# A change to a kernel

A Trainium2 kernel in raw Bass. Each change is traced through the code before it is run; then its result is given, and at the end why.

## The inputs

From the reference program:

~~~python
kernel_name = 'mk_vit_tower_d1_tok_img768_r4_a41bc5'
~~~

The reference program's inputs, by name, type and shape:

~~~text
x: float32 [16, 3, 96, 96]
L0_tok_conv_w: float32 [192, 3, 16, 16]
L0_tok_conv_b: float32 [192]
L0_tok_pos_table: float32 [1024, 192]
L0_attn_w_in: float32 [576, 192]
L0_attn_w_out: float32 [192, 192]
L0_ffn_Wg: float32 [128, 192]
L0_ffn_e_bias: float32 [128]
L0_ffn_W_gate_up: float32 [128, 192, 928]
L0_ffn_W_down: float32 [128, 464, 192]
L0_ffn_Wsg: float32 [192, 928]
L0_ffn_Wsu: float32 [192, 928]
L0_ffn_Wsd: float32 [928, 192]
~~~

## The kernel

This version passes the check below. Parts that the changes do not touch are left out, as marked.

~~~python
from contextlib import ExitStack
import numpy as np
import concourse.bass as bass
from concourse import mybir
F32 = mybir.dt.float32
BF16 = mybir.dt.bfloat16
I32 = mybir.dt.int32
U32 = mybir.dt.uint32
ALU = mybir.AluOpType
ACT = mybir.ActivationFunctionType
AX = mybir.AxisListType
RMAX = bass.bass_isa.ReduceOp.max
IMAGES, CHANNELS, SIDE, PATCH = 16, 3, 96, 16
GRID = SIDE // PATCH
SEQ = GRID * GRID
TOKENS = IMAGES * SEQ
PIXELS = CHANNELS * PATCH * PATCH
PIX_CHUNKS = PIXELS // 128
D = 192
HALF = D // 2
TABLE_SIDE = 32
TT = 96
NT = TOKENS // TT
PIECES = 3
HEADS, HD = 12, 16
HEADS_HALF = HEADS // 2
PAIRS = IMAGES // 2
SLOT = 64
ROW = HEADS * SEQ
REP = 3
GROUPS = HEADS // REP
E, TOPK, CAP, INNER = 128, 6, 192, 464
WIDE = 2 * INNER
DOWN_FULL = 3
DOWN_REST = INNER - DOWN_FULL * 128
KEPT_MAX = TOKENS * TOPK
XROWS = KEPT_MAX + TT
XCOLS = D + 2
ITEMS_MAX = E + KEPT_MAX // (TT + 1)
PASSES_MAX = ITEMS_MAX // 2 + 1
STEPS, LAG = 2 * NT, 2
RANKS_STEP, TABLES_STEP = 4, 6
POOL_STEPS = 7
TABLE = ITEMS_MAX + 7
RING = 4
NOWHERE = 65536.0
ROUTE_SCALE = 2.5
MAGIC = 12582912.0
QMAX = 127.0
TINY = 1e-8
EPS = 1e-5
C_IDENT = 0
C_BEFORE = 128
C_ONES = 256
C_POS = 384
C_COUNT = C_POS + TOKENS
C_HEADK = C_COUNT + TABLE
C_HEADV = C_HEADK + HEADS_HALF * SEQ
C_INDEX = C_HEADV + D
C_END = C_INDEX + 3
def constants():
# ... lines 62 to 69 left out
    for p in range(HALF):
        h = p // HD
        c[p, C_HEADK + h * SEQ:C_HEADK + (h + 1) * SEQ] = 1
    for p in range(REP * SEQ):
        for h in range(HEADS):
            if h % REP == p // SEQ:
                c[p, C_HEADV + h * HD:C_HEADV + (h + 1) * HD] = 1
    c[:, C_INDEX] = np.arange(128)
    c[:, C_INDEX + 2] = np.arange(128) + TOKENS
    return c
def table_steps():
    edges = np.arange(1.0 / TABLE_SIDE, 1.0, 1.0 / TABLE_SIDE, dtype=np.float32)
    at = np.arange(0.0, 1.0 - 1e-6, 1.0 / GRID, dtype=np.float32)
    return [int(v) for v in np.searchsorted(edges, at, side="right")]
def vit_tower(nc, patches, conv_w, conv_b, pos_table, w_in, w_out, w_gate, e_bias,
              w_gate_up, w_down, ws_gate, ws_up, ws_down, consts, out):
    steps = table_steps()
    x_rows = nc.dram_tensor("x_rows", [XROWS, XCOLS], F32).ap()
    sums = [nc.dram_tensor(name, [TOKENS + TT, D], F32).ap() for name in ("sums_even", "sums_odd")]
    with ExitStack() as ctx:
        def sem(name):
            return ctx.enter_context(nc.semaphore(name))
        def keep(name, shape, dt=F32):
            return ctx.enter_context(nc.sbuf_tensor(name, shape, dt))
        cst = keep("cst", [128, C_END])
        ident = cst[:, C_IDENT:C_IDENT + 128]
        before = cst[:, C_BEFORE:C_BEFORE + 128]
        ones = cst[:, C_ONES:C_ONES + 128]
        count = cst[:, C_COUNT:C_COUNT + TABLE]
        ident_b = keep("ident_b", [128, 128], BF16)
        before_b = keep("before_b", [128, 128], BF16)
        ones_b = keep("ones_b", [128, 128], BF16)
        h = keep("h", [TT, NT, D])
        wg = keep("wg", [HALF, 2, E])
        bias = keep("bias", [TT, E])
        sh_gu = keep("sh_gu", [HALF, 2, 2, WIDE])
        sh_d = keep("sh_d", [128, 2, DOWN_FULL + 1, D])
        stat = keep("stat", [TT, NT, 6])
        mv = keep("mv", [TT, NT, 2])
        nrm = keep("nrm", [TT, 4, NT])
        zrow = keep("zrow", [TT, XCOLS])
        am = keep("am", [128, 12])
        gm = keep("gm", [128, 12])
        sc = keep("sc", [128, 40])
        magic = keep("magic", [128, 1])
        ps = ctx.enter_context(nc.psum_tensor("ps", [128, 8, 512], F32))
        def bank_b(i, n):
            return ps[:, i, 0:n // 2].bitcast(BF16)
        with ExitStack() as part:
            def attn(name, shape, dt=F32):
                return part.enter_context(nc.sbuf_tensor(name, shape, dt))
            xp = attn("xp", [128, PIX_CHUNKS, TOKENS])
            cw = attn("cw", [128, PIX_CHUNKS, D])
            pos = attn("pos", [SEQ + 1, D])
            z = attn("z", [TT, NT, D])
            zT = attn("zT", [HALF, 2, TOKENS])
            wi = attn("wi", [HALF, 2, 3 * D])
            wi_q = attn("wi_q", [HALF, 2, 3 * D])
# ... lines 128 to 132 left out
            k_blk = attn("k_blk", [HALF, 2, IMAGES, HEADS_HALF * SEQ], BF16)
            v = attn("v", [REP * SEQ, IMAGES, D])
            v_blk = attn("v_blk", [REP * SEQ, IMAGES, D], BF16)
            s = attn("s", [128, PAIRS, ROW])
            row = attn("row", [128, 4, PAIRS * HEADS])
            a_q = attn("a_q", [128, PAIRS, ROW], BF16)
            aT = attn("aT", [REP * SEQ, PAIRS, GROUPS, 2, SLOT], BF16)
            headk_b = attn("headk_b", [HALF, HEADS_HALF * SEQ], BF16)
            c_t = attn("c_t", [128, PAIRS, D])
            c_q = attn("c_q", [128, PAIRS, D], BF16)
            cT = attn("cT", [HALF, 2, TOKENS], BF16)
            zq = qk[:, 0:2, :].rearrange("p a (b c) -> p (a b) c", c=D)
# ... lines 145 to 151 left out
        def moe(name, shape, dt=F32):
            return ctx.enter_context(nc.sbuf_tensor(name, shape, dt))
# ... lines 154 to 196 left out
        sh_y = moe("sh_y", [TT, NT, D])
        (WI_S, WI_I, WO_S, WO_I, Z_S, Z_I, Q_S, K_S, V_S, Q_I, K_I, V_I, S_U, S_S, S_I,
         A_S, A_I, C_U, C_S, C_I, Y_U, Y_S, Y_I, R_S, R_I, T0) = range(26)
        def col(i, p=128):
            return sc[0:p, i:i + 1]
        ld_conv, ld_pix, ld_const, ld_pos = sem("ld_conv"), [sem(f"ld_pix{i}") for i in range(PIECES)], sem("ld_const"), sem("ld_pos")
        ld_wi, ld_wo, ld_wg, ld_shared = sem("ld_wi"), sem("ld_wo"), sem("ld_wg"), sem("ld_shared")
        zeroed = sem("zeroed")
        rows_zeroed = sem("rows_zeroed")
        consts_b = sem("consts_b")
        conv_done, h_ready = sem("conv_done"), sem("h_ready")
        var_ready, std_ready = sem("var_ready"), sem("std_ready")
        zrep_ready = sem("zrep_ready")
        z_ready, zT_done, zT_ready = sem("z_ready"), sem("zT_done"), sem("zT_ready")
        amax, gmax = sem("amax"), sem("gmax")
        scaled = sem("scaled")
        wi_shift, wi_ready, wo_shift, wo_ready = sem("wi_shift"), sem("wi_ready"), sem("wo_shift"), sem("wo_ready")
        proj_done, proj_copied, proj_max = sem("proj_done"), sem("proj_copied"), sem("proj_max")
        qkv_shift, v_rounded, kblk_ready, vblk_ready, q_ready = sem("v_rounded"), sem("qkv_shift"), sem("kblk_ready"), sem("vblk_ready"), sem("q_ready")
        k_ready = sem("k_ready")
        s_done, s_copied, s_max = sem("s_done"), sem("s_copied"), sem("s_max")
        s_shift, s_diff, e_done, a_ready = sem("s_shift"), sem("s_diff"), sem("e_done"), sem("a_ready")
        aT_done, aT_ready, c_done, c_shift, c_ready = sem("aT_done"), sem("aT_ready"), sem("c_done"), sem("c_shift"), sem("c_ready")
        cT_done, cT_ready, y_done, y_shift = sem("cT_done"), sem("cT_ready"), sem("y_done"), sem("y_shift")
        zq_ready = sem("zq_ready")
        r_ready, mean_done, sq_ready, sq_done = sem("r_ready"), sem("mean_done"), sem("sq_ready"), sem("sq_done")
        rn_ready, rn_shift, z_shift = sem("rn_ready"), sem("rn_shift"), sem("z_shift")
        z2_ready, z2T_done, z2T_ready = sem("z2_ready"), sem("z2T_done"), sem("z2T_ready")
        logits_done, sig_ready = sem("logits_done"), sem("sig_ready")
        mask_ready, rank_done, kept_ready, base_done = sem("mask_ready"), sem("rank_done"), sem("kept_ready"), sem("base_done")
        tiles_ready, start_done, hot_ready, table_done = sem("tiles_ready"), sem("start_done"), sem("hot_ready"), sem("table_done")
        tables_ready, pairs_ready, scattered = sem("tables_ready"), sem("pairs_ready"), sem("scattered")
        place_ready, zcopy_ready = sem("place_ready"), sem("zcopy_ready")
        sh_gu_done, sh_silu, sh_u_ready, sh_in_ready = sem("sh_gu_done"), sem("sh_silu"), sem("sh_u_ready"), [sem("sh_in_by_pool"), sem("sh_in_by_dve")]
        sh_T_done, sh_T_ready, sh_y_done, sh_y_ready = sem("sh_T_done"), sem("sh_T_ready"), sem("sh_y_done"), sem("sh_y_ready")
        sums_ready, sums_stored = sem("sums_ready"), sem("sums_stored")
        gu_loaded, d_loaded, rest_loaded, weights_ready = sem("gu_loaded"), sem("d_loaded"), sem("rest_loaded"), sem("weights_ready")
        def both(name):
            return [sem(name + "_even"), sem(name + "_odd")]
# ... lines 236 to 244 left out
        def repeat_tokens(engine_copy, kc):
            return engine_copy(z_rep[:, kc, :, :].rearrange("p b (a k) -> p b a k", a=REP),
                               zT[:, kc, :].rearrange("p (b k) -> p b k", b=IMAGES).unsqueeze(2).to_broadcast([HALF, IMAGES, REP, SEQ]))
        def product_ready(n):
            return (sh_in_ready[0], n + 1) if n < POOL_STEPS else (sh_in_ready[1], n - POOL_STEPS + 1)
        block = ctx.enter_context(nc.Block())
        @block.sync
        def _(sp):
            sp.dma_start(cw[:], conv_w).then_inc(ld_conv, 16)
            for i in range(PIECES):
                piece = slice(i * TOKENS // PIECES, (i + 1) * TOKENS // PIECES)
                sp.dma_start(xp[:, :, piece], patches[:, :, piece]).then_inc(ld_pix[i], 16)
            sp.dma_start(wi[:], w_in).then_inc(ld_wi, 16)
            sp.dma_start(wo[:], w_out).then_inc(ld_wo, 16)
            sp.dma_start(cst[:, 0:C_POS], consts[:, 0:C_POS]).then_inc(ld_const, 16)
            sp.dma_start(cst[:, C_COUNT:C_END], consts[:, C_COUNT:C_END]).then_inc(ld_const, 16)
            for i in range(2):
                part = slice(i * INNER, (i + 1) * INNER)
                sp.dma_start(sh_gu[:, i, :, 0:INNER], ws_gate[:, part].rearrange("(c p) n -> p c n", p=HALF)).then_inc(ld_shared, 16)
                sp.dma_start(sh_gu[:, i, :, INNER:WIDE], ws_up[:, part].rearrange("(c p) n -> p c n", p=HALF)).then_inc(ld_shared, 16)
                full = ws_down[i * INNER:i * INNER + DOWN_FULL * 128, :]
                sp.dma_start(sh_d[:, i, 0:DOWN_FULL, :], full.rearrange("(c p) n -> p c n", p=128)).then_inc(ld_shared, 16)
                sp.dma_start(sh_d[0:DOWN_REST, i, DOWN_FULL, :], ws_down[i * INNER + DOWN_FULL * 128:(i + 1) * INNER, :]).then_inc(ld_shared, 16)
            sp.wait_ge(tables_ready, 1)
            sp.wait_ge(rows_zeroed, 16)
            n_used = sp.value_load(tab[0:1, 4, 1:2], min_val=1, max_val=E)
            with sp.Fori(0, n_used) as i:
                expert = sp.value_load(tab[0:1, 2, bass.ds(i, 1)], min_val=0, max_val=E - 1)
                free_at = sp.value_load(tab[0:1, 3, bass.ds(i, 1)], min_val=1, max_val=ITEMS_MAX + 2)
                sp.wait_ge(yy_done, free_at)
                sp.nop()
                slot = (i + 1) % RING
                sp.dma_start(r_gu[:, bass.ds(slot, 1), :].rearrange("p a (c n) -> p (a c) n", c=2),
                             w_gate_up[bass.ds(expert, 1)].rearrange("a (c p) n -> p (a c) n", p=HALF)).then_inc(gu_loaded, 16)
                sp.dma_start(r_d[:, bass.ds(slot, 1), 0:DOWN_FULL * D].rearrange("p a (c n) -> p (a c) n", n=D),
                             w_down[bass.ds(expert, 1), 0:DOWN_FULL * 128, :].rearrange("a (c p) n -> p (a c) n", p=128)).then_inc(d_loaded, 16)
                sp.dma_start(r_d[0:DOWN_REST, bass.ds(slot, 1), DOWN_FULL * D:(DOWN_FULL + 1) * D].rearrange("p a n -> p (a n)"),
                             w_down[bass.ds(expert, 1), DOWN_FULL * 128:INNER, :].rearrange("a p n -> p (a n)")).then_inc(rest_loaded, 16)
                sp.wait_ge(d_loaded, 16 * i + 16)
                sp.wait_ge(rest_loaded, 16 * i + 16)
                sp.wait_ge(gu_loaded, 16 * i + 16)
                sp.sem_inc(weights_ready, 1)
            passes = sp.value_load(tab[0:1, 4, 2:3], min_val=1, max_val=PASSES_MAX)
            evens = sp.value_load(tab[0:1, 4, 3:4], min_val=1, max_val=ITEMS_MAX // 2 + 1)
            for j in range(2):
                sp.wait_ge(y_added[j], 16 * (evens, passes)[j] + 16)
                sp.sem_inc(weights_ready, 1)
                sp.dma_start(last[:, j, :, :], sums[j][0:TOKENS, :].rearrange("(t p) d -> p t d", p=TT)).then_inc(last_loaded[j], 16)
            sp.wait_ge(last_added, 1)
            sp.wait_ge(x_loaded[1], 16 * passes + 16)
            sp.wait_ge(y_added[0], 16 * passes + 16)
            sp.sem_inc(weights_ready, 1)
            sp.dma_start(out.rearrange("(t p) d -> p t d", p=TT), last[:, 0, :, :]).then_inc(stored, 16)
            sp.wait_ge(stored, 16)
        @block.gpsimd
        def _(pool):
            pool.memset(am[:], 0.0).then_inc(zeroed, 1)
            pool.memset(magic[:], MAGIC).then_inc(zeroed, 1)
            pool.memset(q_q[:], 0.0).then_inc(zeroed, 1)
            pool.memset(aT[:], 0.0).then_inc(zeroed, 1)
            pool.memset(zrow[:], 0.0).then_inc(zeroed, 1)
            n = [0]
            def all_max(first, width=1):
                n[0] += 1
                pool.wait_ge(amax, n[0])
                pool.partition_all_reduce(gm[:, first:first + width], am[:, first:first + width], 128, RMAX).then_inc(gmax, 1)
            all_max(0)
            all_max(1)
            all_max(2)
            all_max(3, 3)
            pool.wait_ge(qkv_shift, 5)
            pool.wait_ge(ld_const, 32)
            pool.tensor_scalar(v[:], v[:], MAGIC, None, ALU.subtract).then_inc(v_rounded, 1)
            pool.wait_ge(v_rounded, 1)
            pool.tensor_tensor(v_blk[:], v[:], cst[0:REP * SEQ, C_HEADV:C_HEADV + D].unsqueeze(1).to_broadcast([REP * SEQ, IMAGES, D]),
                               ALU.mult).then_inc(vblk_ready, 1)
            all_max(6)
            all_max(7)
            all_max(8)
            all_max(9)
            all_max(10)
            pool.wait_ge(zeroed, 5)
            pool.dma_start(x_rows.rearrange("(a p) c -> p a c", p=TT),
                           zrow[:, :].unsqueeze(1).to_broadcast([TT, XROWS // TT, XCOLS])).then_inc(rows_zeroed, 16)
            pool.dma_start(sums[0][TOKENS:TOKENS + TT, :], zrow[:, 0:D]).then_inc(y_added[0], 16)
            pool.dma_start(sums[1].rearrange("(a p) d -> p a d", p=TT),
                           zrow[:, 0:D].unsqueeze(1).to_broadcast([TT, NT + 1, D])).then_inc(y_added[1], 16)
            def shared_product(n):
                pool.wait_ge(sh_silu, n + 1)
                pool.wait_ge(sh_u_ready, n + 1)
                if n >= LAG:
                    pool.wait_ge(sh_T_done, n - LAG + 1)
                pool.tensor_tensor(sh_i[:, n % LAG, :], sh_g[:, n % LAG, :], sh_u[:, n % LAG, :], ALU.mult).then_inc(sh_in_ready[0], 1)
            for n in range(POOL_STEPS - 1):
# ... lines 339 to 362 left out
        @block.scalar
        def _(act):
            act.dma_start(cst[0:SEQ + 1, C_POS:C_COUNT], consts[0:SEQ + 1, C_POS:C_COUNT]).then_inc(ld_pos, 16)
            for i in range(GRID):
                for a in range(2):
                    first = steps[i] * TABLE_SIDE + steps[3 * a]
                    step = steps[1] - steps[0]
                    act.dma_start(pos[GRID * i + 3 * a:GRID * i + 3 * a + 3, :],
                                  pos_table[first:first + 2 * step + 1:step, :]).then_inc(ld_pos, 16)
            act.dma_start(pos[SEQ:SEQ + 1, :], conv_b).then_inc(ld_pos, 16)
            act.dma_start(wg[:], w_gate).then_inc(ld_wg, 16)
            act.dma_start(bias[:], e_bias.partition_broadcast(TT)).then_inc(ld_wg, 16)
            act.wait_ge(zeroed, 2)
            act.wait_ge(scaled, 1)
            act.activation(wi_q[:], wi[:], ACT.Identity, bias=magic[0:HALF, :], scale=col(WI_I, HALF)).then_inc(wi_shift, 1)
            act.wait_ge(scaled, 2)
            act.activation(wo[:], wo[:], ACT.Identity, bias=magic[0:HALF, :], scale=col(WO_I, HALF)).then_inc(wo_shift, 1)
            for i in range(3):
                act.wait_ge(conv_done, i + 1)
                act.activation(h[:, 2 * i:2 * i + 2, :], ps[0:TT, i, 0:2 * D].rearrange("p (a c) -> p a c", a=2), ACT.Copy).then_inc(h_ready, 1)
            act.wait_ge(var_ready, 1)
            act.activation(nrm[:, 1, :], nrm[:, 0, :], ACT.Sqrt).then_inc(std_ready, 1)
            for g in range(4):
                half, kc = g // 2, g % 2
                act.wait_ge(zT_done, g + 1)
# ... lines 388 to 393 left out
                act.activation(qk[:, m, half * 288:(half + 1) * 288], ps[0:HALF, g, 0:288], ACT.Copy).then_inc(proj_copied, 1)
            for g in range(8):
                act.wait_ge(proj_done, 8 + g + 1)
                act.activation(v[:, 2 * g:2 * g + 2, :], ps[0:REP * SEQ, g, 0:2 * D].rearrange("p (a c) -> p a c", a=2), ACT.Copy).then_inc(proj_copied, 1)
            act.wait_ge(scaled, 4)
            for c in range(2):
                for first, inverse in ((2, K_I), (0, Q_I)):
                    act.activation(qk[:, first + c, :], qk[:, first + c, :], ACT.Identity, bias=magic[0:HALF, :], scale=col(inverse, HALF)).then_inc(qkv_shift, 1)
            act.activation(v[:, :, :], v[:, :, :], ACT.Identity, bias=magic[0:REP * SEQ, :], scale=col(V_I, REP * SEQ)).then_inc(qkv_shift, 1)
            for p in range(PAIRS):
                act.wait_ge(s_done, p + 1)
                act.activation(s[:, p, :], ps[:, p, 0:ROW], ACT.Copy).then_inc(s_copied, 1)
            act.wait_ge(scaled, 5)
            act.activation(row[:, 0, :], row[:, 0, :], ACT.Identity, bias=magic[:, :], scale=col(S_I)).then_inc(s_shift, 1)
            for p in range(PAIRS):
                act.activation(s[:, p, :], s[:, p, :], ACT.Identity, bias=magic[:, :], scale=col(S_I)).then_inc(s_shift, 1)
            for p in range(PAIRS):
                act.wait_ge(s_diff, p + 1)
                act.activation(s[:, p, :], s[:, p, :], ACT.Exp, scale=col(S_S)).then_inc(e_done, 1)
            for p in range(PAIRS):
                act.wait_ge(aT_done, p + 1)
                act.activation(aT[:, p, :, :, 0:SEQ],
                               bank_b(p % 4, 512)[0:REP * SEQ, :].rearrange("p (g i q) -> p g i q", g=GROUPS, i=2)[:, :, :, 0:SEQ],
                               ACT.Copy).then_inc(aT_ready, 1)
            act.wait_ge(scaled, 3)
            act.activation(zq, z[:, :, :], ACT.Identity, bias=magic[0:TT, :], scale=col(Z_I, TT)).then_inc(z_shift, 1)
            act.wait_ge(scaled, 7)
            for p in range(0, PAIRS, 2):
                act.activation(c_t[:, p:p + 2, :], ps[:, 4 + p // 2, 0:2 * D].rearrange("p (a c) -> p a c", a=2),
                               ACT.Identity, bias=magic[:, :], scale=col(C_I)).then_inc(c_shift, 1)
            for p in range(PAIRS):
                act.wait_ge(cT_done, p + 1)
                act.activation(cT[:, :, 2 * p * SEQ:2 * (p + 1) * SEQ].rearrange("p c (i q) -> p c i q", i=2),
                               bank_b(p % 4, 256)[0:HALF, :].rearrange("p (c i q) -> p c i q", c=2, i=2)[:, :, :, 0:SEQ],
                               ACT.Copy).then_inc(cT_ready, 1)
            act.wait_ge(scaled, 8)
            for i in range(3):
                act.activation(y_t[:, 2 * i:2 * i + 2, :], ps[0:TT, 4 + i, 0:2 * D].rearrange("p (a c) -> p a c", a=2),
                               ACT.Identity, bias=magic[0:TT, :], scale=col(Y_I, TT)).then_inc(y_shift, 1)
            act.wait_ge(sq_ready, 1)
            act.activation(sq, cen.rearrange("p (a b) c -> p a b c", b=2), ACT.Square).then_inc(sq_ready, 1)
            act.wait_ge(var_ready, 2)
            act.activation(bn[:, 1, :], bn[:, 0, :], ACT.Sqrt).then_inc(std_ready, 1)
            act.wait_ge(scaled, 9)
            act.activation(cen, cen, ACT.Identity, bias=magic[0:TT, :], scale=col(R_I, TT)).then_inc(rn_shift, 1)
            act.wait_ge(var_ready, 3)
            act.activation(nrm[:, 1, :], nrm[:, 0, :], ACT.Sqrt).then_inc(std_ready, 1)
            for g in range(4):
                half, kc = g // 2, g % 2
                act.wait_ge(z2T_done, g + 1)
                act.activation(z2T[:, kc, half * 288:(half + 1) * 288], ps[0:HALF, g, 0:288], ACT.Copy).then_inc(z2T_ready, 1)
            for i in range(2):
                n = 4 if i == 0 else 2
                act.wait_ge(logits_done, i + 1)
                act.activation(sig[:, 4 * i:4 * i + n, :], ps[0:TT, 4 + i, 0:n * E].rearrange("p (a c) -> p a c", a=n), ACT.Sigmoid).then_inc(sig_ready, 1)
# ... lines 449 to 493 left out
        def _(pe):
            pe.sem_inc(yy_done, 1)
            pe.wait_ge(ld_conv, 16)
            for t in range(NT):
# ... lines 498 to 505 left out
                if t % 2:
                    mm.then_inc(conv_done, 1)
            def turned(src, first_bank, ready, done):
                for g in range(4):
                    half, kc = g // 2, g % 2
                    pe.wait_ge(ready, 3 * half + 3)
                    for j in range(3):
                        mm = pe.transpose(ps[0:HALF, first_bank + g, j * TT:(j + 1) * TT],
                                          src[:, 3 * half + j, kc * HALF:(kc + 1) * HALF], ident[0:TT, 0:TT])
                    mm.then_inc(done, 1)
            pe.wait_ge(ld_const, 32)
# ... lines 517 to 545 left out
            pe.wait_ge(vblk_ready, 1)
            pe.wait_ge(s_copied, PAIRS)
            pe.wait_ge(consts_b, 3)
            for p in range(PAIRS + 1):
                if p < PAIRS:
                    pe.wait_ge(a_ready, p + 1)
                    if p >= 4:
                        pe.wait_ge(aT_ready, p - 3)
# ... lines 554 to 557 left out
                if p >= 1:
# ... lines 559 to 566 left out
                    mm.then_inc(c_done, 1)
            pe.wait_ge(aT_ready, PAIRS)
            for p in range(PAIRS):
                pe.wait_ge(c_ready, p // 2 + 1)
# ... lines 571 to 575 left out
                mm.then_inc(cT_done, 1)
            pe.wait_ge(cT_ready, PAIRS)
            pe.wait_ge(wo_ready, 1)
            for t in range(NT):
# ... lines 580 to 614 left out
            def shared_turn(n):
                pe.wait_ge(*product_ready(n))
                for c in range(DOWN_FULL + 1):
                    rows = 128 if c < DOWN_FULL else DOWN_REST
                    mm = pe.transpose(ps[0:rows, 2, c * TT:(c + 1) * TT], sh_i[:, n % LAG, c * 128:c * 128 + rows], ident[0:TT, 0:TT])
                mm.then_inc(sh_T_done, 1)
            def shared_down(n):
                t, half = n // 2, n % 2
                pe.wait_ge(sh_T_ready, 2 * n + 2)
                if half == 0 and t >= 1:
                    pe.wait_ge(sh_y_ready, t)
                for c in range(DOWN_FULL + 1):
                    rows = 128 if c < DOWN_FULL else DOWN_REST
                    mm = pe.matmul(ps[0:TT, 3, 0:D], sh_iT[0:rows, c, :], sh_d[0:rows, half, c, :],
                                   start=(half == 0 and c == 0), stop=(half == 1 and c == DOWN_FULL))
                mm.then_inc(sh_y_done, 1)
            def ranks():
                for t in range(NT):
                    pe.wait_ge(mask_ready, t + 1)
                    for j in range(t):
                        pe.matmul(ps[0:TT, 6 + t // 4, (t % 4) * E:(t % 4 + 1) * E], ones_b[0:TT, 0:TT], mask[:, j, :], start=(j == 0), stop=False)
                    pe.matmul(ps[0:TT, 6 + t // 4, (t % 4) * E:(t % 4 + 1) * E], before_b[0:TT, 0:TT], mask[:, t, :], start=(t == 0), stop=True)
                pe.wait_ge(sig_ready, 2)
                for t in range(NT):
                    mm = pe.matmul(ps[:, 5, 0:1], mask[:, t, :], ones_b[0:TT, 0:1], start=(t == 0), stop=(t == NT - 1))
                mm.then_inc(rank_done, 1)
            def bases():
                pe.wait_ge(kept_ready, 1)
                pe.matmul(ps[0:TT, 5, 128:256], kept_b[:, :], before_b[:, :], start=True, stop=True)
                pe.matmul(ps[:, 5, 256:260], before_b[:, :], ecol_b[:, :], start=True, stop=True).then_inc(base_done, 1)
            def tables():
                pe.wait_ge(hot_ready, 1)
                for dst, value in ((ps[0:1, 4, 0:TABLE], 0), (ps[0:1, 5, 0:TABLE], 1)):
                    for second in range(2):
                        pe.matmul(dst, ecol[:, 8 + 4 * second + value:9 + 4 * second + value], oh[:, second, :],
                                  start=(second == 0), stop=(second == 1))
                pe.matmul(ps[0:1, 5, 256:256 + TABLE], ecol[:, 10:11], oh[:, 2, :], start=True, stop=True)
                pe.matmul(ps[0:1, 4, 256:256 + TABLE], ecol[:, 11:12], oh[:, 3, :], start=True, stop=True)
                pe.matmul(ps[0:1, 6, 0:2], ones[:, 0:1], ecol[:, 4:6], start=True, stop=True)
                pe.matmul(ps[0:TT, 7, 0:TABLE], lim_col[:, 0, :], oh[:, 0, :], start=True, stop=False)
                pe.matmul(ps[0:TT, 7, 0:TABLE], lim_col[:, 1, :], oh[:, 1, :], start=False, stop=True).then_inc(table_done, 1)
# ... lines 656 to 675 left out
            def turn_x(j, done):
                for kc in range(2):
                    mm = pe.transpose(ps[0:HALF, 4, kc * TT:(kc + 1) * TT], xt[:, j, kc * HALF:(kc + 1) * HALF], ident[0:TT, 0:TT])
                mm.then_inc(done, 1)
# ... lines 680 to 682 left out
            with pe.Fori(0, passes) as i:
# ... lines 684 to 686 left out
                for j in range(2):
# ... lines 688 to 706 left out
                    if j == 0:
                        down = pe.value_load(tab[0:1, 5, bass.ds(2 * i, 1)], min_val=0, max_val=E)
                    else:
                        down = order[0]
                    wd = r_d[:, bass.ds(down % RING, 1), :].rearrange("p a n -> p (a n)")
                    pe.wait_ge(iT_ready[q], now)
                    pe.wait_ge(y_ready[j], now)
                    for c in range(DOWN_FULL + 1):
                        rows = 128 if c < DOWN_FULL else DOWN_REST
                        mm = pe.matmul(ps[0:TT, 3, 0:D], innerT[0:rows, c, :], wd[0:rows, c * D:(c + 1) * D],
                                       start=(c == 0), stop=(c == DOWN_FULL))
                    mm.then_inc(yy_done, 1)
        @block.vector
        def _(dve):
            chain = [0]
            def link(ins):
                chain[0] += 1
                ins.then_inc(dve_chain, 1)
                dve.wait_ge(dve_chain, chain[0])
            scales = [0]
            def scale(first, unit, size, inverse, n):
                scales[0] += 1
                dve.wait_ge(gmax, n)
                if unit is None:
                    link(dve.tensor_scalar(col(T0), gm[:, first:first + 1], TINY, None, ALU.max))
                else:
                    link(dve.tensor_scalar(col(T0), gm[:, first:first + 1], col(unit), TINY, ALU.mult, ALU.max))
                link(dve.tensor_scalar(col(size), col(T0), 1.0 / QMAX, None, ALU.mult))
                link(dve.reciprocal(col(inverse), col(size)))
                if unit is not None:
                    link(dve.tensor_tensor(col(inverse), col(inverse), col(unit), ALU.mult))
            def root(var, std, t1, t2, n):
                dve.wait_ge(std_ready, n)
                link(dve.reciprocal(t1, std))
                link(dve.scalar_tensor_tensor(t2, t1, -0.5, var, ALU.mult, ALU.mult))
                link(dve.tensor_tensor(t2, t2, t1, ALU.mult))
                link(dve.scalar_tensor_tensor(t2, t2, 1.5, t1, ALU.add, ALU.mult))
            dve.wait_ge(zeroed, 5)
            dve.wait_ge(ld_wi, 16)
            dve.tensor_reduce(am[0:HALF, 0:1], wi[:], AX.XY, ALU.max, apply_absolute_value=True).then_inc(amax, 1)
            dve.wait_ge(ld_wo, 16)
            dve.tensor_reduce(am[0:HALF, 1:2], wo[:], AX.XY, ALU.max, apply_absolute_value=True).then_inc(amax, 1)
            scale(0, None, WI_S, WI_I, 1)
            dve.sem_inc(scaled, 1)
            scale(1, None, WO_S, WO_I, 2)
            dve.sem_inc(scaled, 1)
            dve.wait_ge(wi_shift, 1)
            dve.tensor_scalar(wi_q[:], wi_q[:], MAGIC, None, ALU.subtract).then_inc(wi_ready, 1)
            dve.wait_ge(wo_shift, 1)
            dve.tensor_scalar(wo_q[:], wo[:], MAGIC, None, ALU.subtract).then_inc(wo_ready, 1)
            dve.wait_ge(ld_const, 32)
            dve.tensor_copy(ident_b[:], ident).then_inc(consts_b, 1)
# ... lines 759 to 761 left out
            def layer_norm(dst, ready, n):
                for t in range(NT):
                    ins = dve.bn_stats(stat[:, t, :], h[:, t, :])
                link(ins)
                for t in range(NT):
                    ins = dve.bn_aggr(mv[:, t, :], stat[:, t, :])
                link(ins)
                dve.tensor_scalar(nrm[:, 0, :], mv[:, :, 1], EPS, None, ALU.add).then_inc(var_ready, 1)
                root(nrm[:, 0, :], nrm[:, 1, :], nrm[:, 2, :], nrm[:, 3, :], n)
                for t in range(NT):
                    dve.tensor_scalar(dst[:, t, :], h[:, t, :], mv[:, t, 0:1], nrm[:, 3, t:t + 1], ALU.subtract, ALU.mult).then_inc(ready, 1)
            dve.wait_ge(h_ready, 3)
            layer_norm(z, z_ready, 1)
            dve.wait_ge(z_ready, NT)
            dve.tensor_reduce(am[0:TT, 2:3], z[:], AX.XY, ALU.max, apply_absolute_value=True).then_inc(amax, 1)
            scale(2, None, Z_S, Z_I, 3)
            dve.sem_inc(scaled, 1)
            dve.wait_ge(zT_ready, 4)
            repeat_tokens(dve.tensor_copy, 1).then_inc(zrep_ready, 1)
            for g in range(8):
                dve.wait_ge(proj_copied, g + 1)
                dve.tensor_reduce(row[0:HALF, 0, g:g + 1], qk[:, g // 2, (g % 2) * 288:(g % 2 + 1) * 288], AX.X, ALU.max, apply_absolute_value=True).then_inc(proj_max, 1)
            for g in range(8):
                dve.wait_ge(proj_copied, 8 + g + 1)
                dve.tensor_reduce(row[0:REP * SEQ, 0, 8 + g:9 + g], v[:, 2 * g:2 * g + 2, :], AX.XY, ALU.max, apply_absolute_value=True).then_inc(proj_max, 1)
            dve.wait_ge(proj_max, 16)
            dve.tensor_reduce(am[0:HALF, 3:5], row[0:HALF, 0, 0:8].rearrange("p (a b) -> p a b", a=2), AX.X, ALU.max)
            dve.tensor_reduce(am[0:REP * SEQ, 5:6], row[0:REP * SEQ, 0, 8:16], AX.X, ALU.max).then_inc(amax, 1)
            dve.wait_ge(gmax, 4)
            three = [sc[:, i:i + 3] for i in (T0, Q_S, Q_I)]
            link(dve.tensor_scalar(three[0], gm[:, 3:6], col(WI_S), TINY, ALU.mult, ALU.max))
            link(dve.tensor_scalar(three[1], three[0], 1.0 / QMAX, None, ALU.mult))
            dve.scalar_tensor_tensor(col(S_U), col(Q_S), 1.0 / float(np.sqrt(HD)), col(K_S), ALU.mult, ALU.mult)
            link(dve.reciprocal(three[2], three[1]))
            dve.tensor_scalar(three[2], three[2], col(WI_S), None, ALU.mult).then_inc(scaled, 1)
            for c in range(2):
                dve.wait_ge(qkv_shift, 2 * c + 1)
                link(dve.tensor_scalar(k_q[:, c, :], qk[:, 2 + c, :], MAGIC, None, ALU.subtract))
                dve.tensor_tensor(k_blk[:, c, :, :].rearrange("p b (h k) -> p b h k", h=HEADS_HALF),
                                  k_q[:, c, :].rearrange("p (b k) -> p b k", b=IMAGES).unsqueeze(2).to_broadcast([HALF, IMAGES, HEADS_HALF, SEQ]),
                                  headk_b[:].rearrange("p (h k) -> p h k", h=HEADS_HALF).unsqueeze(1).to_broadcast([HALF, IMAGES, HEADS_HALF, SEQ]),
                                  ALU.mult).then_inc(kblk_ready, 1)
                dve.wait_ge(qkv_shift, 2 * c + 2)
                dve.tensor_scalar(q_q[:, c, :, 0:SEQ], qk[:, c, :].rearrange("p (b s) -> p b s", s=SEQ),
                                  MAGIC, None, ALU.subtract).then_inc(q_ready, 1)
            for p in range(PAIRS):
                dve.wait_ge(s_copied, p + 1)
                src = s[:, p, :].rearrange("p (h k) -> p h k", h=HEADS)
                dve.tensor_reduce(row[:, 0, p * HEADS:(p + 1) * HEADS], src, AX.X, ALU.max)
                dve.tensor_reduce(row[:, 1, p * HEADS:(p + 1) * HEADS], src, AX.X, ALU.min).then_inc(s_max, 1)
            dve.wait_ge(s_max, PAIRS)
            dve.tensor_reduce(am[:, 6:7], row[:, 0:2, :], AX.XY, ALU.max, apply_absolute_value=True).then_inc(amax, 1)
            scale(6, S_U, S_S, S_I, 5)
            dve.sem_inc(scaled, 1)
            dve.wait_ge(s_shift, 1)
            heads = lambda x, i, p: x[:, i, p * HEADS:(p + 1) * HEADS].unsqueeze(2).to_broadcast([128, HEADS, SEQ])
            for p in range(PAIRS):
                dve.wait_ge(s_shift, p + 2)
                src = s[:, p, :].rearrange("p (h k) -> p h k", h=HEADS)
                dve.tensor_tensor(src, src, heads(row, 0, p), ALU.subtract).then_inc(s_diff, 1)
            for p in range(PAIRS):
                dve.wait_ge(e_done, p + 1)
                ins = dve.tensor_reduce(row[:, 2, p * HEADS:(p + 1) * HEADS], s[:, p, :].rearrange("p (h k) -> p h k", h=HEADS), AX.X, ALU.add)
            link(ins)
            link(dve.reciprocal(row[:, 3, :], row[:, 2, :]))
            dve.tensor_reduce(am[:, 7:8], row[:, 3, :], AX.X, ALU.max).then_inc(amax, 1)
            scale(7, None, A_S, A_I, 6)
            link(dve.tensor_scalar(row[:, 2, :], row[:, 3, :], col(A_I), None, ALU.mult))
            for p in range(PAIRS):
                src = s[:, p, :].rearrange("p (h k) -> p h k", h=HEADS)
                link(dve.tensor_tensor(src, src, heads(row, 2, p), ALU.mult))
                dve.tensor_scalar(a_q[:, p, :], s[:, p, :], MAGIC, MAGIC, ALU.add, ALU.subtract).then_inc(a_ready, 1)
            dve.sem_inc(scaled, 1)
            link(dve.tensor_tensor(col(C_U), col(A_S), col(V_S), ALU.mult))
            for p in range(0, PAIRS, 2):
                dve.wait_ge(c_done, p + 2)
                ins = dve.tensor_reduce(row[:, 0, p // 2:p // 2 + 1], ps[:, 4 + p // 2, 0:2 * D], AX.X, ALU.max, apply_absolute_value=True)
            link(ins)
            dve.tensor_reduce(am[:, 8:9], row[:, 0, 0:4], AX.X, ALU.max).then_inc(amax, 1)
            scale(8, C_U, C_S, C_I, 7)
            link(dve.tensor_tensor(col(Y_U), col(C_S), col(WO_S), ALU.mult))
            dve.sem_inc(scaled, 1)
            for p in range(0, PAIRS, 2):
                dve.wait_ge(c_shift, p // 2 + 1)
                dve.tensor_scalar(c_q[:, p:p + 2, :], c_t[:, p:p + 2, :], MAGIC, None, ALU.subtract).then_inc(c_ready, 1)
            dve.wait_ge(z_shift, 1)
            dve.tensor_scalar(zq, zq, MAGIC, col(Z_S, TT), ALU.subtract, ALU.mult).then_inc(zq_ready, 1)
            for i in range(3):
                dve.wait_ge(y_done, i + 1)
                ins = dve.tensor_reduce(row[0:TT, 1, i:i + 1], ps[0:TT, 4 + i, 0:2 * D], AX.X, ALU.max, apply_absolute_value=True)
            link(ins)
            dve.tensor_reduce(am[0:TT, 9:10], row[0:TT, 1, 0:3], AX.X, ALU.max).then_inc(amax, 1)
            scale(9, Y_U, Y_S, Y_I, 8)
            dve.sem_inc(scaled, 1)
            dve.wait_ge(y_shift, 3)
            link(dve.tensor_scalar(y_t, y_t, MAGIC, col(Y_S, TT), ALU.subtract, ALU.mult))
            dve.wait_ge(zq_ready, 1)
            dve.tensor_tensor(r, y_t, zq, ALU.add).then_inc(r_ready, 1)
            dve.wait_ge(mean_done, 1)
            link(dve.tensor_scalar(bn[:, 0, :], ps[0:TT, 7, 0:D], 1.0 / TOKENS, None, ALU.mult))
            dve.wait_ge(r_ready, 1)
            dve.tensor_tensor(cen, r, bn[:, 0, :].unsqueeze(1).to_broadcast([TT, NT, D]), ALU.subtract).then_inc(sq_ready, 1)
            dve.wait_ge(sq_done, 1)
            dve.tensor_scalar(bn[:, 0, :], ps[0:TT, 7, D:2 * D], 1.0 / TOKENS, EPS, ALU.mult, ALU.add).then_inc(var_ready, 1)
            root(bn[:, 0, :], bn[:, 1, :], bn2[:, 0, :], bn2[:, 1, :], 2)
            link(dve.tensor_tensor(cen, cen, bn2[:, 1, :].unsqueeze(1).to_broadcast([TT, NT, D]), ALU.mult))
            dve.tensor_reduce(am[0:TT, 10:11], cen, AX.XY, ALU.max, apply_absolute_value=True).then_inc(amax, 1)
            scale(10, None, R_S, R_I, 9)
            dve.sem_inc(scaled, 1)
            dve.wait_ge(rn_shift, 1)
            link(dve.tensor_scalar(y_t, cen, MAGIC, col(R_S, TT), ALU.subtract, ALU.mult))
            link(dve.tensor_tensor(h[:], h[:], y_t, ALU.add))
            layer_norm(z2, z2_ready, 3)
            def shared_product(n):
                dve.wait_ge(sh_silu, n + 1)
                dve.wait_ge(sh_gu_done, 2 * n + 2)
                dve.wait_ge(sh_T_done, n - LAG + 1)
                dve.tensor_tensor(sh_i[:, n % LAG, :], sh_g[:, n % LAG, :], ps[0:TT, 1, 0:INNER], ALU.mult).then_inc(sh_in_ready[1], 1)
            dve.wait_ge(ld_wg, 32)
            dve.tensor_copy(count_b[:], count[0:TT, 0:E])
            for i in range(2):
                first, n = (0, 4) if i == 0 else (4, 2)
                tiles = range(first, first + n)
                some = slice(first, first + n)
                dve.wait_ge(sig_ready, i + 1)
                link(dve.tensor_tensor(choice[:, some, :], sig[:, some, :],
                                       bias[:].unsqueeze(1).to_broadcast([TT, n, E]), ALU.add))
                for t in tiles:
                    ins = dve.max(top[:, t, :], choice[:, t, :])
                link(ins)
                for t in tiles:
                    ins = dve.max_index(topi[:, t, :], top[:, t, :], choice[:, t, :])
                link(ins)
                link(dve.tensor_copy(topb[:, some, :], topi[:, some, 0:TOPK]))
                for t in tiles:
                    link(dve.tensor_tensor(eq[:, t, :, :], count_b[:].unsqueeze(1).to_broadcast([TT, TOPK, E]),
                                           topb[:, t, :].unsqueeze(2).to_broadcast([TT, TOPK, E]), ALU.is_equal))
                    dve.tensor_reduce(late[:, t, :], eq[:, t, :, :].rearrange("p k e -> p e k"), AX.X, ALU.add).then_inc(place_ready, 1)
                dve.wait_ge(place_ready, first + n)
                dve.tensor_copy(mask[:, some, :], late[:, some, :]).then_inc(mask_ready, n)
            def chosen(slot, values):
                return dve.tensor_tensor(pick[:, slot, :, :], eq[:, t, :, :],
                                         values[:, t, :].unsqueeze(1).to_broadcast([TT, TOPK, E]), ALU.mult)
            for t in range(NT):
                ins = chosen(0, sig)
                if t >= 1:
                    ins = chosen(1, place)
                link(ins)
                if t >= 1:
                    dve.tensor_reduce(dest[:, t, :], pick[:, 1, :, :], AX.X, ALU.add)
# ... lines 912 to 915 left out
                dve.tensor_scalar(pairs[:, t, :, D], weight[:, t, :], wsum[:, 2, t:t + 1], ROUTE_SCALE, ALU.mult, ALU.mult)
                dve.tensor_scalar(pairs[:, t, :, D + 1], cst[0:TT, C_INDEX:C_INDEX + 1].to_broadcast([TT, TOPK]), float(t * TT), None, ALU.add)
                if t == 0:
                    dve.wait_ge(rank_done, 1)
# ... lines 920 to 923 left out
                    dve.tensor_copy(ecol_b[:, :], ecol[:, 0:4])
                    dve.tensor_copy(kept_b[:, :], ecol[:, 0:1].to_broadcast([128, TT])).then_inc(kept_ready, 1)
                    for i in range(2):
                        n = 4 if i == 0 else 2
                        rank = ps[0:TT, 6 + i, 0:n * E].rearrange("p (a e) -> p a e", a=n)
                        ins = dve.tensor_scalar(late[:, 4 * i:4 * i + n, :], rank, float(CAP), NOWHERE, ALU.is_ge, ALU.mult)
# ... lines 930 to 941 left out
                if t == 0:
# ... lines 943 to 958 left out
                    dve.tensor_copy(lim_col[:, 0, :], ecol[:, 0:1].to_broadcast([128, TT]))
                    dve.tensor_copy(lim_col[:, 1, :], ecol[:, 15:16].to_broadcast([128, TT])).then_inc(hot_ready, 1)
                if t == 3:
                    dve.wait_ge(table_done, 1)
# ... lines 963 to 987 left out
            dve.wait_ge(first_x, 16)
            dve.tensor_tensor(cur[:, 0, :], xt[:, 0, D:D + 2], no_and_dummy, ALU.subtract).then_inc(noted[0], 1)
            dve.wait_ge(tables_ready, 1)
            dve.sem_inc(y_ready[0], 1)
# ... lines 992 to 994 left out
            with dve.Fori(0, passes) as i:
# ... lines 996 to 998 left out
                for j in range(2):
# ... lines 1000 to 1012 left out
                    dve.wait_ge(inner_ready[q], now)
                    dve.tensor_tensor(cur[:, q, :], xt[:, q, D:D + 2], no_and_dummy, ALU.subtract).then_inc(noted[q], 1)
                    dve.wait_ge(yy_done, 2 * i + (j + 2))
                    dve.wait_ge(goal_ready[q], soon)
# ... lines 1017 to 1020 left out
_NAMES = ["patches", "conv_w", "conv_b", "pos_table", "w_in", "w_out", "w_gate", "e_bias",
          "w_gate_up", "w_down", "ws_gate", "ws_up", "ws_down", "consts"]
def kernel(x, L0_tok_conv_w, L0_tok_conv_b, L0_tok_pos_table, L0_attn_w_in, L0_attn_w_out, L0_ffn_Wg,
# ... lines 1024 to 1026 left out
    def halves(w):
        return np.ascontiguousarray(np.asarray(w).T.reshape(2, HALF, -1).transpose(1, 0, 2))
# ... lines 1029 to 1040 left out
    for name, a in zip(_NAMES, values):
        arrays[f"in_{name}"] = np.ascontiguousarray(a)
        args.append(nc.dram_tensor(f"in_{name}", a.shape, mybir.dt.from_np(a.dtype), kind="ExternalInput").ap())
    out = nc.dram_tensor("out_h", (IMAGES, SEQ, D), F32, kind="ExternalOutput").ap()
# ... lines 1045 to 1048 left out
~~~

## The check

Each version is built for the chip and then run in the instruction-level simulator with its race detector on. The run must end, and the outputs must be finite and agree with the reference within bounds. A version can fail by a data race, a semaphore race, a deadlock, NaN or inf, wrong values, a read of memory that it has not written, or a refusal by the build. The simulator fills memory that was never written with NaN and refuses most reads of bytes that still belong to an earlier tile.

## Change 1, to the kernel above

~~~diff
--- before.py
+++ after.py
@@ -25,6 +25,7 @@
 HEADS, HD = 12, 16
 HEADS_HALF = HEADS // 2
 PAIRS = IMAGES // 2
+DVE_PAIRS, POOL_PAIRS = 2, 3
 SLOT = 64
 ROW = HEADS * SEQ
 REP = 3
@@ -112,6 +113,8 @@
         gm = keep("gm", [128, 12])
         sc = keep("sc", [128, 40])
         magic = keep("magic", [128, 1])
+        minus_magic = keep("minus_magic", [128, 1])
+        spare = keep("spare", [1, 1])
         ps = ctx.enter_context(nc.psum_tensor("ps", [128, 8, 512], F32))
         def bank_b(i, n):
             return ps[:, i, 0:n // 2].bitcast(BF16)
@@ -216,6 +219,7 @@
         k_ready = sem("k_ready")
         s_done, s_copied, s_max = sem("s_done"), sem("s_copied"), sem("s_max")
         s_shift, s_diff, e_done, a_ready = sem("s_shift"), sem("s_diff"), sem("e_done"), sem("a_ready")
+        a_scaled, factor_ready, a_by_pool = sem("a_scaled"), sem("factor_ready"), sem("a_by_pool")
         aT_done, aT_ready, c_done, c_shift, c_ready = sem("aT_done"), sem("aT_ready"), sem("c_done"), sem("c_shift"), sem("c_ready")
         cT_done, cT_ready, y_done, y_shift = sem("cT_done"), sem("cT_ready"), sem("y_done"), sem("y_shift")
         zq_ready = sem("zq_ready")
@@ -300,6 +304,7 @@
         def _(pool):
             pool.memset(am[:], 0.0).then_inc(zeroed, 1)
             pool.memset(magic[:], MAGIC).then_inc(zeroed, 1)
+            pool.memset(minus_magic[:], -MAGIC).then_inc(zeroed, 1)
             pool.memset(q_q[:], 0.0).then_inc(zeroed, 1)
             pool.memset(aT[:], 0.0).then_inc(zeroed, 1)
             pool.memset(zrow[:], 0.0).then_inc(zeroed, 1)
@@ -312,18 +317,20 @@
             all_max(1)
             all_max(2)
             all_max(3, 3)
-            pool.wait_ge(qkv_shift, 5)
+            all_max(6)
             pool.wait_ge(ld_const, 32)
-            pool.tensor_scalar(v[:], v[:], MAGIC, None, ALU.subtract).then_inc(v_rounded, 1)
             pool.wait_ge(v_rounded, 1)
             pool.tensor_tensor(v_blk[:], v[:], cst[0:REP * SEQ, C_HEADV:C_HEADV + D].unsqueeze(1).to_broadcast([REP * SEQ, IMAGES, D]),
                                ALU.mult).then_inc(vblk_ready, 1)
-            all_max(6)
             all_max(7)
+            for p in range(PAIRS - POOL_PAIRS, PAIRS):
+                pool.wait_ge(factor_ready, 1)
+                src = s[:, p, :].rearrange("p (h k) -> p h k", h=HEADS)
+                pool.tensor_tensor(src, src, row[:, 2, p * HEADS:(p + 1) * HEADS].unsqueeze(2).to_broadcast([128, HEADS, SEQ]), ALU.mult).then_inc(a_by_pool, 1)
             all_max(8)
             all_max(9)
             all_max(10)
-            pool.wait_ge(zeroed, 5)
+            pool.wait_ge(zeroed, 6)
             pool.dma_start(x_rows.rearrange("(a p) c -> p a c", p=TT),
                            zrow[:, :].unsqueeze(1).to_broadcast([TT, XROWS // TT, XCOLS])).then_inc(rows_zeroed, 16)
             pool.dma_start(sums[0][TOKENS:TOKENS + TT, :], zrow[:, 0:D]).then_inc(y_added[0], 16)
@@ -372,7 +379,7 @@
             act.dma_start(pos[SEQ:SEQ + 1, :], conv_b).then_inc(ld_pos, 16)
             act.dma_start(wg[:], w_gate).then_inc(ld_wg, 16)
             act.dma_start(bias[:], e_bias.partition_broadcast(TT)).then_inc(ld_wg, 16)
-            act.wait_ge(zeroed, 2)
+            act.wait_ge(zeroed, 6)
             act.wait_ge(scaled, 1)
             act.activation(wi_q[:], wi[:], ACT.Identity, bias=magic[0:HALF, :], scale=col(WI_I, HALF)).then_inc(wi_shift, 1)
             act.wait_ge(scaled, 2)
@@ -403,9 +410,13 @@
             for p in range(PAIRS):
                 act.wait_ge(s_done, p + 1)
                 act.activation(s[:, p, :], ps[:, p, 0:ROW], ACT.Copy).then_inc(s_copied, 1)
+            act.wait_ge(qkv_shift, 5)
+            act.activation(v[:, :, :], v[:, :, :], ACT.Identity, bias=minus_magic[0:REP * SEQ, :]).then_inc(v_rounded, 1)
+            act.activation(spare[:], zrow[0:1, 0:1], ACT.Exp)
             act.wait_ge(scaled, 5)
-            act.activation(row[:, 0, :], row[:, 0, :], ACT.Identity, bias=magic[:, :], scale=col(S_I)).then_inc(s_shift, 1)
-            for p in range(PAIRS):
+            first = DVE_PAIRS * HEADS
+            act.activation(row[:, 0, first:], row[:, 0, first:], ACT.Identity, bias=magic[:, :], scale=col(S_I)).then_inc(s_shift, 1)
+            for p in range(DVE_PAIRS, PAIRS):
                 act.activation(s[:, p, :], s[:, p, :], ACT.Identity, bias=magic[:, :], scale=col(S_I)).then_inc(s_shift, 1)
             for p in range(PAIRS):
                 act.wait_ge(s_diff, p + 1)
@@ -430,6 +441,7 @@
             for i in range(3):
                 act.activation(y_t[:, 2 * i:2 * i + 2, :], ps[0:TT, 4 + i, 0:2 * D].rearrange("p (a c) -> p a c", a=2),
                                ACT.Identity, bias=magic[0:TT, :], scale=col(Y_I, TT)).then_inc(y_shift, 1)
+            act.activation(spare[:], zrow[0:1, 0:1], ACT.Sqrt)
             act.wait_ge(sq_ready, 1)
             act.activation(sq, cen.rearrange("p (a b) c -> p a b c", b=2), ACT.Square).then_inc(sq_ready, 1)
             act.wait_ge(var_ready, 2)
@@ -741,7 +753,7 @@
                 link(dve.scalar_tensor_tensor(t2, t1, -0.5, var, ALU.mult, ALU.mult))
                 link(dve.tensor_tensor(t2, t2, t1, ALU.mult))
                 link(dve.scalar_tensor_tensor(t2, t2, 1.5, t1, ALU.add, ALU.mult))
-            dve.wait_ge(zeroed, 5)
+            dve.wait_ge(zeroed, 6)
             dve.wait_ge(ld_wi, 16)
             dve.tensor_reduce(am[0:HALF, 0:1], wi[:], AX.XY, ALU.max, apply_absolute_value=True).then_inc(amax, 1)
             dve.wait_ge(ld_wo, 16)
@@ -813,10 +825,13 @@
             dve.tensor_reduce(am[:, 6:7], row[:, 0:2, :], AX.XY, ALU.max, apply_absolute_value=True).then_inc(amax, 1)
             scale(6, S_U, S_S, S_I, 5)
             dve.sem_inc(scaled, 1)
-            dve.wait_ge(s_shift, 1)
             heads = lambda x, i, p: x[:, i, p * HEADS:(p + 1) * HEADS].unsqueeze(2).to_broadcast([128, HEADS, SEQ])
+            first = DVE_PAIRS * HEADS
+            dve.tensor_scalar(row[:, 0, 0:first], row[:, 0, 0:first], col(S_I), MAGIC, ALU.mult, ALU.add)
+            link(dve.tensor_scalar(s[:, 0:DVE_PAIRS, :], s[:, 0:DVE_PAIRS, :], col(S_I), MAGIC, ALU.mult, ALU.add))
             for p in range(PAIRS):
-                dve.wait_ge(s_shift, p + 2)
+                if p >= DVE_PAIRS:
+                    dve.wait_ge(s_shift, p - DVE_PAIRS + 2)
                 src = s[:, p, :].rearrange("p (h k) -> p h k", h=HEADS)
                 dve.tensor_tensor(src, src, heads(row, 0, p), ALU.subtract).then_inc(s_diff, 1)
             for p in range(PAIRS):
@@ -826,11 +841,22 @@
             link(dve.reciprocal(row[:, 3, :], row[:, 2, :]))
             dve.tensor_reduce(am[:, 7:8], row[:, 3, :], AX.X, ALU.max).then_inc(amax, 1)
             scale(7, None, A_S, A_I, 6)
-            link(dve.tensor_scalar(row[:, 2, :], row[:, 3, :], col(A_I), None, ALU.mult))
-            for p in range(PAIRS):
-                src = s[:, p, :].rearrange("p (h k) -> p h k", h=HEADS)
-                link(dve.tensor_tensor(src, src, heads(row, 2, p), ALU.mult))
-                dve.tensor_scalar(a_q[:, p, :], s[:, p, :], MAGIC, MAGIC, ALU.add, ALU.subtract).then_inc(a_ready, 1)
+            dve.tensor_scalar(row[:, 2, :], row[:, 3, :], col(A_I), None, ALU.mult).then_inc(factor_ready, 1)
+            dve.wait_ge(factor_ready, 1)
+            for p in range(PAIRS + 1):
+                if p < PAIRS - POOL_PAIRS:
+                    src = s[:, p, :].rearrange("p (h k) -> p h k", h=HEADS)
+                    ins = dve.tensor_tensor(src, src, heads(row, 2, p), ALU.mult)
+                    if p == 0:
+                        link(ins)
+                    else:
+                        ins.then_inc(a_scaled, 1)
+                if p >= 1:
+                    if p - 1 >= PAIRS - POOL_PAIRS:
+                        dve.wait_ge(a_by_pool, p - PAIRS + POOL_PAIRS)
+                    elif p >= 2:
+                        dve.wait_ge(a_scaled, p - 1)
+                    dve.tensor_scalar(a_q[:, p - 1, :], s[:, p - 1, :], MAGIC, MAGIC, ALU.add, ALU.subtract).then_inc(a_ready, 1)
             dve.sem_inc(scaled, 1)
             link(dve.tensor_tensor(col(C_U), col(A_S), col(V_S), ALU.mult))
             for p in range(0, PAIRS, 2):
~~~

### Trace

1. The diff, in order.
- Constants: `DVE_PAIRS, POOL_PAIRS = 2, 3`.
- SBUF: `minus_magic` [128,1] and `spare` [1,1], fp32.
- Semaphores: `a_scaled`, `factor_ready`, `a_by_pool`.
- Pool start: a sixth memset counted on `zeroed`.
- Pool middle: `all_max(6)` moves ahead of the `v_blk` product, the rounding of `v` and its `qkv_shift` wait leave, three in-place products on `s` pairs 5 to 7 join, and the last wait becomes `zeroed` 6.
- Scalar: `zeroed` 6, rounding of `v`, an Exp and a Sqrt into `spare`, and the shift of `row`/`s` only from pair 2.
- Vector: `zeroed` 6, its own shift of pairs 0 and 1, and the scaling of `s` pipelined and shared with Pool.

2. `zeroed`. Pool now issues memsets of `am`, `magic`, `minus_magic`, `q_q`, `aT` and `zrow`, which is six increments. The printed waits are all 6 (Scalar, Vector, Pool). No memset waits for anything, so Scalar waiting longer cannot form a cycle. `minus_magic` and `zrow` are written before Scalar reads them. The count closes at 6.

3. Pool's `all_max` numbering. The calls are 0, 1, 2, (3,3), 6, 7, 8, 9, 10, so n runs 1 to 9. The Vector calls `scale(6,...,5)` and `scale(7,...,6)` expect `gmax` 5 and 6 for columns 6 and 7. Moving the `v_blk` product between those two calls leaves the numbers intact.

4. Can the later `v_blk` make a cycle? Pool waits `amax` 5, which Vector gives after `s_copied` 8. Scalar makes those copies from `s_done`. PE's printed `pe.wait_ge(vblk_ready, 1)` stands directly ahead of the `s_copied` wait and the `a_ready` loop. The matmuls that raise `s_done` are in the left-out lines before it; the printed order puts no `vblk_ready` wait ahead of them. Scalar then issues the `v` rounding before `act.wait_ge(scaled, 5)`, so `v_rounded` does not depend on Pool reaching anything later. Pool makes `v_blk`, then serves `all_max(7)`. No cycle is found.

5. The `v` rounding. Scalar's five `qkv_shift` increments are four for `qk` and one for `v`; `act.wait_ge(qkv_shift, 5)` therefore means that the in-place shift of `v` has completed. The new activation computes v·1 + (−MAGIC); the skill's ScalarE page gives scale and bias as one fused fp32 operation, and subtracting MAGIC from a shifted integer is exact. Its `bias=minus_magic[0:REP * SEQ, :]` covers 108 partitions, matching `v`. Pool reads after `v_rounded` 1. The crossed names `v_rounded`/`qkv_shift` are only strings; the Python variables stay distinct.

6. The two writes to `spare`. Each reads `zrow[0:1, 0:1]`, which is zero: exp gives 1 and sqrt gives 0, both finite. `zrow` is otherwise only a source for Pool's DMAs in the printed lines. Could the two writes to `spare` race? Both are on Scalar, which the skill states is a strict FIFO, with many cross-engine waits between (`s_diff`, `aT_done`, `scaled` 7). Nothing reads `spare`. This closes.

7. Vector's shift of pairs 0 and 1. `row[:, 0, 0:24]` is shifted without a link, then `s[:, 0:2, :]` with one. Are the inputs complete? `s` was copied under `s_copied`, `row` under `s_max` 8, and `col(S_I)` is linked as the last step of `scale`. The skill warns that Vector's drain is not a visibility fence, so does the one link cover the first instruction too? The increment belongs to a later instruction of the same in-order engine, and the `row` write is issued one full instruction ahead; the skill also says that one intervening Vector instruction removes the stale read. Here both an intervening instruction and a completed wait stand before the subtract. Closed.

8. Disjointness and counts for the shift. Scalar touches `row[:, 0, 24:]` and pairs 2 to 7, Vector columns 0 to 23 and pairs 0 and 1. `s_shift` is 1 for `row`, then 2 for pair 2, up to 7 for pair 7. Vector waits `p - DVE_PAIRS + 2`: p=2 gives 2, p=4 gives 4, p=7 gives 7. Pairs 0 and 1 read only Vector's own slice, so the removed `s_shift` 1 wait leaves nothing uncovered. `s_diff` still counts 8 in order.

9. Values of that shift. Vector rounds the product before adding MAGIC if each op rounds, where Scalar rounds once. A difference needs a product next to a half-integer and is one quantisation step at most. Within pairs 0 and 1 the maximum and the elements take the same operation, so the difference remains non-positive. This is a small numerical risk; the bounds are not printed.

10. The factor. `row[:, 2, :]` was read by a linked reciprocal, then is rewritten with `.then_inc(factor_ready, 1)`; Vector and Pool both wait for 1. Has Pool a path to the exponentials in `s` pairs 5 to 7? Vector waited `e_done` through 8 before the sums whose chain leads to this factor, so yes. No printed line writes `row[:, 2, :]` after that; the later reductions use rows 0 and 1.

11. Pool's products. Pairs 5, 6 and 7 have [128,12,36] fp32 operands in SBUF, with one broadcast input: legal, with no PSUM. The skill warns that consecutive Pool instructions do not synchronise the Q7 cores, but each product stays in its own partitions and a different pair. The earlier `partition_all_reduce` uses `am` and `gm`, not `s`. The shared port with Vector costs time only.

12. The pipelined Vector loop, p from 0 to 8. p=0 multiplies pair 0 and links. p=1 multiplies pair 1 (`a_scaled` 1) and rounds pair 0, already linked. p=2 multiplies pair 2 and rounds pair 1 after `a_scaled` 1. p=4 multiplies pair 4 (`a_scaled` 4) and rounds pair 3 after 3. p=5 multiplies nothing and rounds pair 4 after 4. p=6 rounds pair 5 after `a_by_pool` 6−8+3 = 1; p=8 rounds pair 7 after 3. `a_ready` reaches 8 in pair order, as PE expects. Vector never multiplies a Pool pair.

13. Overlays and later phases. `s`, `row` and `v` are scoped and their bytes can be reused by the expert-phase tensors. Pool's new reads and writes end before `a_by_pool` 3, which Vector waits for before the last `a_ready`; PE, Scalar and the later `gmax` steps follow from there. The `v` rounding is ordered before `vblk_ready`. The allocation lines are partly left out, but the printed order places the new accesses before the rest of attention.

14. `scaled` stays 5 after the scores, 6 after `a_q`, 7 after C; Scalar's later waits for 7, 8 and 9 agree. Space grows by a few bytes per partition and three semaphores; no total can be formed.

15. Weighing. Every wait count agrees, each new buffer is written before it is read, and no cycle appears. The riskiest new access is Pool's in-place product on `s` pairs 5 to 7 shared with Vector; `dve.wait_ge(a_by_pool, p - PAIRS + POOL_PAIRS)` on one side and `pool.wait_ge(factor_ready, 1)` on the other close it. The remaining doubts are the double rounding of step 9 and the left-out lines. The forecast is a pass.

Verdict before the run: it passes the check (chance of passing: 88 in 100).

### Result

The version passed the check.

## Why change 1 passed

A near version failed with a data race:

~~~text
RaceCondition: Single-core race (core 0)
READ(v) without proper synchronization with prior op WRITE(v) which is Activation instruction #48, but this READ is only synchronized with Activation instructions through #47.
Prior Instruction I-494 : ACT Activation out=[dt.float32@v_set:[[3072, 108], [1, 3072]]] in=[dt.float32@v_set:[[3072, 108], [1, 3072]], dt.float32@magic_set:[[1, 108], [1, 1]], dt.float32@sc_set+11:[[40, 108], [1, 1]], 0] func=ActivationFunctionType.Identity  update:S[v_rounded]++1
[cut]
~~~

From that version to this one:

~~~diff
--- before.py
+++ after.py
@@ -411,4 +411,5 @@
                 act.wait_ge(s_done, p + 1)
                 act.activation(s[:, p, :], ps[:, p, 0:ROW], ACT.Copy).then_inc(s_copied, 1)
+            act.wait_ge(qkv_shift, 5)
             act.activation(v[:, :, :], v[:, :, :], ACT.Identity, bias=minus_magic[0:REP * SEQ, :]).then_inc(v_rounded, 1)
             act.activation(spare[:], zrow[0:1, 0:1], ACT.Exp)
~~~

The most fragile place is the rounding of `v`, which moved from Pool to Scalar. The activation that shifts `v` in place and the one that adds `minus_magic` now sit on one engine, and the second reads what the first wrote.

The line that keeps this right is `act.wait_ge(qkv_shift, 5)`. Four increments come from `qk`; the fifth is the shift of `v`.

The near version differs only by lacking that line, and its run reported `READ(v)` against the write of Activation #48, "only synchronized with Activation instructions through #47". The message prints the semaphore as `v_rounded` because the code assigns `sem("v_rounded")` to the variable `qkv_shift`. Coverage through #47 likely comes from Vector's wait for four shifts, passed on through PE's `s_done`; the fifth had no such return path.

The deciding rule, from the message, is that queue order alone does not order a read after a write on Scalar. The Trainium skill's VectorE page agrees, measuring stale same-engine reads, one of them of a ScalarE accumulator output. Before the change, `pool.wait_ge(qkv_shift, 5)` protected Pool's rounding.

The shared scaling also holds: `factor_ready` 1 opens Pool's products, and Vector rounds pairs 5, 6 and 7 after `a_by_pool` 1, 2 and 3.

On a chip. No chip run of this version is shown, and a pass in the simulator leaves that open.

The trace in hindsight. The forecast was right. Step 5 decided it: it counted five `qkv_shift` increments and took the wait for 5 as completion of the `v` shift, the exact line missing from the near version. It did not spell out that this is a same-engine hazard. Recounted: six memsets, nine `all_max` calls, `s_shift` up to 7, `a_scaled` up to 4, `a_by_pool` up to 3, `a_ready` 8. The result settles step 9's rounding doubt for the tested inputs and the simulator only. Step 4 rested partly on left-out PE lines before `vblk_ready`, and step 13 on left-out allocations; the pass shows no deadlock or race there in the simulator.

To carry over. When an operation moves onto the engine that produced its input, keep the completion wait that the old engine had: queue order does not order the read after the write. Count the increments up to the producer itself, here the fifth, and go by the variable rather than the semaphore's printed name.
